# A change to a kernel

A Trainium2 kernel in raw Bass. Each change is traced through the code before it is run; then its result is given, and at the end why.

## The inputs

The reference program's inputs, by name, type and shape:

~~~text
L0_attn_x: float32 [2, 1024, 128]
L0_attn_w_down_q: float32 [64, 128]
L0_attn_w_down_kv: float32 [64, 128]
L0_attn_w_up_q: float32 [1024, 64]
L0_attn_w_up_k: float32 [1024, 64]
L0_attn_w_up_v: float32 [1024, 64]
L0_attn_w_out: float32 [128, 1024]
L0_attn_ln_scale: float32 [128]
L0_attn_ln_bias: float32 [128]
L0_ffn_gate_w: float32 [128, 8]
L0_ffn_gate_b: float32 [8]
L0_ffn_w1: float32 [8, 128, 512]
L0_ffn_b1: float32 [8, 512]
L0_ffn_w2: float32 [8, 512, 128]
L0_ffn_b2: float32 [8, 128]
L0_c: float32 [2, 128]
L0_wmod: float32 [128, 768]
~~~

## The kernel

This version passes the check below. Parts that the changes do not touch are left out, as marked.

~~~python
from contextlib import ExitStack
import numpy as np
import concourse.bass as bass
from concourse import mybir
ALU = mybir.AluOpType
ACT = mybir.ActivationFunctionType
AX = mybir.AxisListType
F32 = mybir.dt.float32
F32R = mybir.dt.float32r
I32 = mybir.dt.int32
P = 128
B, S, D = 2, 1024, 128
H, DH, LAT = 16, 64, 64
NT = B * S // P
TB = S // P
HP = H // 2
NPAIR = B * HP
HALF = 512
QUART = 256
NSTEP = 2 * TB
NGRP = NSTEP // 2
NMAX = 2 * TB
# ... lines 23 to 34 stand in the diff
WIDE_UNITS = [(1, 0), (0, 0), (1, 1), (0, 1)]
def ge(eng, sem, value):
    if value > 0:
        eng.wait_ge(sem, value)
def build(nc, t, out):
    ctx = ExitStack()
    with ctx:
        def sb(name, shape, dt=F32):
            return ctx.enter_context(nc.sbuf_tensor(name, shape, dt))
        def pb(name, shape=(P, HALF), dt=F32):
# ... lines 45 to 53 stand in the diff
        ck = sb("ck", [P, B * S], F32R)
        c_all = sb("c_all", [P, NT, LAT])
        ident = sb("ident", [P, P])
        ones = sb("ones", [P, 64])
        wmod_sb = sb("wmod_sb", [P, 6 * D])
        wd_sb = sb("wd_sb", [P, 2, 2 * LAT])
        c_col = sb("c_col", [P, B])
        c_e = sb("c_e", [P, 3, B])
        c_rep = sb("c_rep", [P, B, P])
        mod = sb("mod", [P, B, 6, D])
        lns = sb("lns", [P, 2])
        bst = sb("bst", [P, NT, 6])
        mv = sb("mv", [P, NT, 2])
# ... lines 67 to 86 left out
        k_hi = sb("k_hi", [P, 3, S], F32R)
        k_lo = sb("k_lo", [P, 3, S], F32R)
        hi_of, lo_of = (q_hi, k_hi), (q_lo, k_lo)
        one_row = sb("one_row", [P, P], F32R)
        neg_row = sb("neg_row", [P, 2, S], F32R)
        probs = sb("probs", [P, 4, 2, HALF])
        mx = sb("mx", [P, 2, 2, TB])
        nm = sb("nm", [P, 2, 2, 4], F32R)
        den = sb("den", [P, HALF])
        denc = sb("denc", [P, 2, 2, 4])
        rc = sb("rc", [P, 2, 2, 4])
        rc_col = sb("rc_col", [P, 2, 8])
        head_row = sb("head_row", [P, 2])
# ... lines 100 to 106 stand in the diff
        xs_dram = [nc.dram_tensor(f"xs_dram{b}", [NSL * P, ROW], F32, kind="Internal").ap() for b in range(B)]
        flat = lambda a: a.rearrange("p a n -> p (a n)")
        p_flat = probs[:].rearrange("p s h n -> p (s h n)")
        wuv_sb = w_first[0:64, 0:H * LAT].rearrange("p (h l) -> p h l", h=H)
        wo_sb = p_flat[0:64, 0:H * D].rearrange("p (h d) -> p h d", h=H)
        g_tmp, g_abs = [probs[:, 2 + n, 0, :].rearrange("p (b m d) -> p b m d", b=B, m=2) for n in range(2)]
# ... lines 113 to 134 stand in the diff
        rev = sb("rev", [P, E])
        thr = sb("thr", [P, TB])
        tix = sb("tix", [P, NSL])
# ... lines 138 to 140 left out
        cmp3 = sb("cmp3", [P, E, NSL])
        tcount = sb("tcount", [P, NSL])
        slot = sb("slot", [P, NT], I32)
        token = sb("token", [P, B * NSL], I32)
        eid = sb("eid", [P, B * NSL], I32)
        ps_s = pb("ps_s", (P, 4, HALF))
        ps_m = pb("ps_m", (P, 2, HALF))
        ps_o = pb("ps_o")
        ps_x = pb("ps_x")
        signals = {
# ... lines 151 to 204 left out
            "out_product": "half a pair's share of the output (tensor)",
# ... lines 206 to 211 left out
            "norm2": "second block input: batch 0's (gpsimd), then batch 1's by halves (vector)",
            "norm2_T": "half of it transposed (tensor)",
            "norm2_features": "and in SBUF (scalar)",
            "logit_product": "a batch's logits (tensor)",
            "logits": "biased, less their maximum (vector)",
            "logit_exp": "their exponentials (scalar)",
            "counts": "running counts of the experts' tokens (vector)",
            "counts_before": "summed over partitions (tensor)",
            "weighted": "a batch's tokens times their score (vector)",
            "slots": "first a batch's slots, then its tiles' experts (vector)",
            "slots_T": "a tile of slots transposed (tensor)",
            "slots_in": "and in SBUF (scalar, then vector)",
            "hidden_product": "a tile's hidden layer (tensor)",
# ... lines 225 to 234 stand in the diff
            sem(n) for n in ("c_in", "wmod_in", "lns_in", "down_in", "rot_in", "vo_in", "gatew_in")]
        x_in = [sem(f"x_in{b}") for b in range(B)]
        up_in = sem("up_in")
# ... lines 238 to 248 stand in the diff
            return NSTEP * p + st + 1
        def n_add(p, st):
# ... lines 251 to 254 left out
        def n_part(p, half):
            return 2 * p + half + 1
# ... lines 257 to 272 left out
        def unit_columns(q, u):
            if q < 2:
                w, half = WIDE_UNITS[u]
                return w, slice(half * HALF, (half + 1) * HALF)
# ... lines 277 to 284 left out
            return n_unit(q, max(need))
        def max_tile(n):
# ... lines 287 to 293 stand in the diff
        V_BANK = [ps_m[:, 0, :], ps_m[:, 0, :]]
        U_BANKS = [(ps_s[:, 0, :], ps_s[:, 1, :]), (ps_s[:, 2, :], ps_s[:, 3, :]), (ps_m[:, 0, :], ps_m[:, 1, :]), (ps_o[:], ps_x[:])]
# ... lines 296 to 301 stand in the diff
            return ps_s[:, 2 * (n % 2):2 * (n % 2) + 2, :] if q == 0 else ps_m[:]
        @block.tensor
        def _(pe):
            pe.wait_ge(s["cond_wide"], 1)
            pe.wait_ge(wmod_in, 16)
            for b in range(B):
                for n in range(2):
                    nc.tensor.matmul(ps_s[:, 2 * b + n, 0:3 * D], c_rep[:, b, :], wmod_sb[:, n * 3 * D:(n + 1) * 3 * D],
                                     start=True, stop=True).then_inc(s["mod_product"], 1)
            def folded():
                pe.wait_ge(vo_in, 32)
                for n, bank in enumerate((ps_m[:, 1, :], ps_o[:])):
# ... lines 314 to 369 left out
            def score(p, st):
# ... lines 371 to 378 left out
                if 0 < p < LAST and st in (11, 15):
                    pe.wait_ge(s["out_added"], n_part(p - 1, st == 15))
                if p == LAST and st == 13:
                    pe.wait_ge(s["out_added"], n_part(p - 1, 0))
# ... lines 383 to 424 left out
            def last_outputs(half):
                pe.wait_ge(s["sums_copied"], n_part(LAST, half))
                if half == 0:
                    pe.wait_ge(s["inverses"], n_den(LAST, 0))
                pe.wait_ge(s["out_added"], n_part(LAST, half) - 1)
# ... lines 430 to 434 left out
                ins.then_inc(s["out_product"], 1)
            def outputs(p, half, bank):
                pe.wait_ge(s["divided"], n_part(p, half))
                if p % HP == 0 and half == 0:
                    pe.wait_ge(s["g_gated"], p // HP + 1)
# ... lines 440 to 442 left out
                ins.then_inc(s["out_product"], 1)
# ... lines 444 to 492 left out
            def counts_before(b):
# ... lines 494 to 496 left out
                nc.tensor.matmul(count_bank[b][:, E:2 * E], ones_sq[:], last_tile, start=True, stop=True).then_inc(s["counts_before"], 1)
            for p in range(NPAIR):
                for g in range(NGRP):
# ... lines 500 to 535 left out
                    elif p > 0:
                        if g in (0, 4, 6):
                            pe.wait_ge(s["probs"], n_step(p, 2 * g + 1))
                        if g == 0:
                            denominators(p - 1, ps_s[:, 2, :])
                        if g == 4:
                            outputs(p - 1, 0, ps_s[:, 3, :])
                        if g == 6:
                            outputs(p - 1, 1, ps_s[:, 3, :])
            pe.wait_ge(s["probs"], NSTEP * NPAIR)
            den_steps(NSTEP - 2)
            pv(LAST, NSTEP - 2)
# ... lines 548 to 558 stand in the diff
                    pe.wait_ge(s["slots"], 2 * (k // (NA * GS)) + 2)
                    pe.wait_ge(weights_in, 16 * E)
                expert[k] = pe.value_load(eid[0:1, k:k + 1], min_val=0, max_val=E - 1)
                pe.wait_ge(s["slots_in"], k + 1)
                pe.wait_ge(expert_in[i], 16 * (k // (2 * GS) + 1))
                ge(pe, s["hidden"], k - 1)
                for c in range(4):
                    ins = nc.tensor.matmul(ps_s[:, i % 2, c * P:(c + 1) * P], w1_sb[i][:, c * P:(c + 1) * P], xT[i % 2],
                                           start=True, stop=True)
# ... lines 568 to 579 stand in the diff
            for k in range(NG * GS):
                up_e(k % (2 * GS), k)
                if k == T_LOG:
                    logits(1)
                if k + 1 < NG * GS and k + 1 != NA * GS:
                    slots_T((k + 1) % (2 * GS), k + 1)
                if k and k != NA * GS:
                    down_e((k - 1) % (2 * GS), k - 1)
                if k == NA * GS - 1:
                    down_e(k % (2 * GS), k)
                    slots_T((k + 1) % (2 * GS), k + 1)
                if k in T_FEAT:
                    h2_features(1, T_FEAT.index(k))
# ... lines 593 to 596 left out
        def _(act):
            act.wait_ge(c_in, 16)
            nc.scalar.activation(c_e[:, 0, :], c_col[:], ACT.Exp, scale=-1.0).then_inc(s["cond_exp"], 1)
# ... lines 600 to 604 left out
            for n in range(4):
                act.wait_ge(s["mod_product"], n + 1)
                dst = mod[:, n // 2, 3 * (n % 2):3 * (n % 2) + 3, :].rearrange("p a d -> p (a d)")
                nc.scalar.copy(dst, ps_s[:, n, 0:3 * D]).then_inc(s["mod_copied"], 1)
            def normalised(dst, src, n):
                act.wait_ge(s["inv_ready"], n + 1)
                for k in range(TB, NT):
                    ins = nc.scalar.activation(dst[:, k, :], src[:, k, :], ACT.Identity, bias=shift[:, k - TB:k - TB + 1],
                                               scale=sd[:, 0, k:k + 1])
# ... lines 614 to 617 left out
            def folded_out():
                for n, bank in enumerate((ps_m[:, 1, :], ps_o[:])):
                    act.wait_ge(s["g_product"], n + 1)
                    nc.scalar.copy(g_raw[:, n * HALF:(n + 1) * HALF], bank).then_inc(s["g_copied"], 1)
            def features(g):
# ... lines 623 to 625 left out
                nc.scalar.activation(hT[:, g * HALF:(g + 1) * HALF], T_BANK[g], ACT.Identity,
                                     bias=lns[:, 1:2], scale=lns[:, 0:1]).then_inc(s["features"], 1)
            def latent_upper(n):
# ... lines 629 to 631 left out
                nc.scalar.copy((cq, ck)[w][:, c:c + HALF], C_BANK[n]).then_inc(s["latent_hi"], 1)
                if n >= 4:
                    nc.scalar.copy(latent_raw[n - 4], C_BANK[n][64:128, :]).then_inc(s["latent_copied"], 1)
            def values_out(b):
                act.wait_ge(s["value_product"], b + 1)
                nc.scalar.copy(c_all[:, TB * b:TB * b + TB, :].rearrange("p a l -> p (a l)"), V_BANK[b]).then_inc(s["values"], 1)
            def upper(q, u):
# ... lines 639 to 642 left out
                nc.scalar.copy(hi_of[w][:, q % 3, c], unit_banks(q, u)[0]).then_inc(s["upper"], 1)
            def expo(p, st):
# ... lines 645 to 650 left out
                nc.scalar.activation(probs[:, st % 4, :, :], ps_s[:, 2 * (st % 2):2 * (st % 2) + 2, :], ACT.Exp,
                                     scale=SCALE).then_inc(s["probs"], 1)
            def o_out(p, half):
                act.wait_ge(s["sums"], NSTEP * p + TB * half + TB)
                ge(act, s["out_product"], n_part(p, half) - (2 if half else 4))
                nc.scalar.copy(ou[:, buf(p, half), :], ps_o[:]).then_inc(s["sums_copied"], 1)
            def den_out(p, bank, half=0):
# ... lines 658 to 660 left out
                nc.scalar.copy(den[:], bank).then_inc(s["den_read"], 1)
# ... lines 662 to 665 left out
            def up_copy(u):
# ... lines 667 to 669 left out
                nc.scalar.copy(turn_b[u], swapped).then_inc(s["up_copied"], 1)
            def upper_1(u):
                w, c = unit_columns(1, u)
                act.wait_ge(s["pool_rotated"], u + 1)
                nc.scalar.copy(hi_of[w][:, 1, c], turn_a[u]).then_inc(s["pool_upper"], 1)
            root(3)
            normalised(h0, x_sb, 0).then_inc(s["norm1"], 1)
# ... lines 677 to 697 left out
            def h2_rows(tiles):
                act.wait_ge(s["inv2_ready"], 1)
                for k in tiles:
                    ins = nc.scalar.activation(h2[:, k, :], x_sb[:, k, :], ACT.Identity, bias=shift[:, k:k + 1],
                                               scale=sd[:, 0, k:k + 1])
                ins.then_inc(s["norm2_rows"], 1)
            def h2T_out(b, g):
                act.wait_ge(s["norm2_T"], 2 * b + g + 1)
                nc.scalar.copy(h2T[:, g * HALF:(g + 1) * HALF], ps_m[:, g, :] if b else ps_x[:]).then_inc(s["norm2_features"], 1)
# ... lines 707 to 733 left out
            def hidden(i, k):
                act.wait_ge(s["hidden_product"], k + 1)
                ge(act, s["y_product"], k - 1)
                for c in range(4):
                    ins = nc.scalar.activation(hid[i % 2][:, c * P:(c + 1) * P], ps_s[:, i % 2, c * P:(c + 1) * P], ACT.Relu,
                                               bias=b1_sb[i][:, c:c + 1])
                ins.then_inc(s["hidden"], 1)
            def slots_out(i, k):
                act.wait_ge(s["slots_T"], k + 1)
                ge(act, s["hidden_product"], k - 1)
# ... lines 744 to 750 stand in the diff
                    slots_out((k + 1) % (2 * GS), k + 1)
                hidden(k % (2 * GS), k)
                if 0 < k <= T_DVE:
                    y_out((k - 1) % (2 * GS), k - 1)
                if k in T_FEAT:
                    h2T_out(1, T_FEAT.index(k))
                if k == T_LOG:
                    exp_logits(1)
            for k in range(NA * GS, NG * GS):
                hidden(k % (2 * GS), k)
        @block.gpsimd
        def _(pool):
            V = nc.gpsimd
            V.memset(ident[:], 0.0).then_inc(s["pool_step"], 1)
            pool.wait_ge(s["pool_step"], 1)
            V.affine_select(out=ident[:], in_=ident[:], compare_op=ALU.not_equal, fill=1.0, base=0,
                            pattern=[[-1, P]], channel_multiplier=1).then_inc(s["tables"], 1)
            V.memset(ones_sq[:], 1.0)
# ... lines 769 to 776 stand in the diff
                            pattern=[[1, P]], channel_multiplier=-1)
            V.iota(rev[:], [[-1, E]], base=E, channel_multiplier=0, allow_small_or_imprecise_dtypes=True)
            V.iota(thr[:], [[P, TB]], base=0, channel_multiplier=0, allow_small_or_imprecise_dtypes=True)
            V.iota(tix[:], [[1, NSL]], base=0, channel_multiplier=0,
                   allow_small_or_imprecise_dtypes=True).then_inc(s["tables"], 1)
            def split(q):
# ... lines 783 to 785 left out
                tiles = lambda a: a.rearrange("p w a c -> p (w a) c")
                hi, lo, whole = tiles(wh[:, q % 2, :, :, :]), tiles(wl[:, q % 2, :, :, :]), tiles(wu[:])
                one = ones_sq[:].unsqueeze(1).to_broadcast([P, 4, P])
                V.tensor_tensor(hi, whole, one, ALU.mult).then_inc(s["weights_split"], 1)
# ... lines 790 to 795 left out
            def gated(b):
                pool.wait_ge(s["g_copied"], 2)
                pool.wait_ge(s["value_product"], b + 1)
                V.tensor_tensor(g_all[:, b, :, :], g_raw.rearrange("p (j d) -> p j d", d=D),
                                mod[:, b, 2:3, :].to_broadcast([P, HP, D]), ALU.mult).then_inc(s["g_gated"], 1)
            def residual(b, step):
                tb = slice(b * TB, (b + 1) * TB)
                if step == 0:
                    pool.wait_ge(s["tile_norm_1" if b else "tile_norm"], TB)
                    V.tensor_tensor(h0[:, tb, :], h0[:, tb, :], wide(b, 2), ALU.mult).then_inc(s["residual"], 1)
                else:
                    pool.wait_ge(s["residual"], 2 * b + 1)
                    V.tensor_tensor(x_sb[:, tb, :], x_sb[:, tb, :], h0[:, tb, :], ALU.add).then_inc(s["residual"], 1)
            def modulate(step):
# ... lines 810 to 815 left out
                V.tensor_tensor(hb, hb, wide(1, 1 - step), (ALU.mult, ALU.add)[step]).then_inc(s["modulated"], 1)
# ... lines 817 to 820 left out
            def latent_lower(n):
# ... lines 822 to 825 left out
                V.tensor_tensor(dst, latent_raw[n - 4], dst.bitcast(F32), ALU.subtract).then_inc(s["latent_lo"], 1)
            def turn_1(u):
# ... lines 828 to 832 left out
                V.tensor_tensor(a, a, cos_sb[:, c], ALU.mult).then_inc(s["pool_turned"], 1)
                V.tensor_tensor(b, b, sin_sb[:, c], ALU.mult).then_inc(s["pool_turned"], 1)
                pool.wait_ge(s["pool_turned"], 2 * u + 2)
                V.tensor_tensor(a, a, b, ALU.add).then_inc(s["pool_rotated"], 1)
# ... lines 837 to 849 left out
            def add(p, st):
                half, kt = divmod(st, TB)
                pool.wait_ge(s["probs"], n_step(p, st))
                if kt == 1:
                    first = probs[:, (st - 1) % 4, :, :]
                    ge(pool, s["den_product"], n_den(p + half - 2))
                else:
                    first = acc[:, buf(p, half), :, :]
                    pool.wait_ge(s["added"], n_add(p, st) - 1)
                V.tensor_tensor(acc[:, buf(p, half), :, :], first, probs[:, st % 4, :, :], ALU.add).then_inc(s["added"], 1)
            def inverse_root_0():
# ... lines 861 to 867 left out
                V.tensor_tensor(shift[:], mv[:, 0:TB, 0], v, ALU.mult).then_inc(step, 1)
                pool.wait_ge(step, 3)
                V.tensor_tensor(shift[:], zero[:, 0:TB], shift[:], ALU.subtract).then_inc(s["inv2_ready"], 1)
            def modulate_2(step):
# ... lines 872 to 876 left out
                V.tensor_tensor(hb, hb, wide(0, 4 - step), (ALU.mult, ALU.add)[step]).then_inc(s[("norm2_scaled", "norm2")[step]], 1)
            def inverse_root(half):
                v = sd[:, 0, TB + 4 * half:TB + 4 * half + 4]
# ... lines 880 to 886 stand in the diff
                    nc.gpsimd.indirect_dma_start(out=xs_dram[b], out_offset=bass.IndirectOffsetOnAxis(ap=slot[:, k:k + 1], axis=0),
                                                 in_=h0_row[:, k, :], in_offset=None).then_inc(scattered, 16)
            for p in range(LAST):
                for st in range(NSTEP):
                    if st % TB:
                        add(p, st)
                    if st == 0 and p == HP + 2:
                        inverse_root_0()
                    if st == 0 and p in (HP + 3, HP + 4):
                        modulate_2(p - HP - 3)
# ... lines 897 to 901 left out
                        pool.wait_ge(s["latent_lo"], p + 4)
                    if st == 0 and p < 4:
# ... lines 904 to 945 stand in the diff
            V = nc.vector
            def then(ins):
                seq[0] += 1
                ins.then_inc(s["vector_step"], 1)
                dve.wait_ge(s["vector_step"], seq[0])
# ... lines 951 to 967 left out
            def inverse(tiles, n):
# ... lines 969 to 971 left out
                if n >= 3:
                    V.scalar_tensor_tensor(out=shift[:], in0=mv[:, ts, 0], scalar=-1.0, in1=sd[:, 0, ts],
                                           op0=ALU.mult, op1=ALU.mult).then_inc(s["inv_ready"], 1)
# ... lines 975 to 993 left out
            normalise(h0, x_sb, T0).then_inc(s["norm0"], 1)
# ... lines 995 to 1011 left out
            def turn(q, u):
# ... lines 1013 to 1016 left out
                V.tensor_tensor(straight, straight, cos_sb[:, c], ALU.mult).then_inc(s["turned"], 1)
                part = tmp[:, 0:c.stop - c.start]
                ge(dve, s["rotated"], n - 1)
                V.tensor_tensor(part, swapped, sin_sb[:, c], ALU.mult).then_inc(s["turned"], 1)
                dve.wait_ge(s["turned"], 2 * n)
                V.tensor_tensor(straight, straight, part, ALU.add).then_inc(s["rotated"], 1)
# ... lines 1023 to 1041 left out
            V.tensor_scalar_add(mod[:, :, 1:5:3, :], mod[:, :, 1:5:3, :], 1.0).then_inc(s["mod_scales"], 1)
# ... lines 1043 to 1046 left out
            V.scalar_tensor_tensor(out=gates, in0=g_tmp, scalar=-1.0, in1=gates,
                                   op0=ALU.add, op1=ALU.mult).then_inc(s["gates"], 1)
# ... lines 1049 to 1068 left out
            def divide(p, half):
# ... lines 1070 to 1072 left out
                V.tensor_tensor(o, o, rr[:, half, :], ALU.mult).then_inc(s["divided"], 1)
            def out_add(p, half, bank):
                dve.wait_ge(s["out_product"], n_part(p, half))
                if p % HP == 0 and half == 0:
                    dve.wait_ge(s["residual"], 2 * (p // HP) + 2)
                k = (p // HP) * TB + 4 * half
                xt = x_sb[:, k:k + 4, :]
                V.tensor_tensor(xt, xt, bank.rearrange("p (t d) -> p t d", d=D), ALU.add).then_inc(s["out_added"], 1)
# ... lines 1081 to 1083 left out
            def out_add_last(half):
                dve.wait_ge(s["out_product"], n_part(LAST, half))
# ... lines 1086 to 1094 left out
                ins.then_inc(s["out_added"], 1)
                dve.wait_ge(s["out_added"], n_part(LAST, half))
# ... lines 1097 to 1109 left out
            def block_out(half):
                tiles = T1[4 * half:4 * half + 4]
# ... lines 1112 to 1119 left out
                V.tensor_tensor(h2[:, ts, :], h2[:, ts, :], wide(3), ALU.add).then_inc(s["norm2"], 1)
# ... lines 1121 to 1125 left out
            def judge(b):
                r = [by_tok(rt[b][:, n, :]) for n in range(8)]
                dve.wait_ge(s["logit_product"], b + 1)
                if b == 0:
                    dve.wait_ge(gatew_in, 32)
                    dve.wait_ge(s["tables"], 2)
                then(V.tensor_tensor(r[2], by_tok(logit_bank[b][:, 0:TB * E]), row(gb_sb[:]), ALU.add))
                then(V.reduce_max(rs[:, 0, :], r[2], AX.X))
                V.tensor_tensor(r[0], r[2], tok(rs[:, 0, :]), ALU.subtract).then_inc(s["logits"], 1)
            def choose(b):
                r = [by_tok(rt[b][:, n, :]) for n in range(8)]
                dve.wait_ge(s["logit_exp"], b + 1)
                then(V.reduce_sum(rs[:, 1, :], r[1], AX.X))
                then(V.reciprocal(rs[:, 2, :], rs[:, 1, :]))
                then(V.tensor_tensor(r[3], r[1], tok(rs[:, 2, :]), ALU.mult))
                then(V.reduce_max(rs[:, 3, :], r[3], AX.X))
                then(V.tensor_tensor(r[4], r[3], tok(rs[:, 3, :]), ALU.is_equal))
                then(V.tensor_tensor(r[4], r[4], row(rev[:]), ALU.mult))
                then(V.reduce_max(rs[:, 4, :], r[4], AX.X))
                then(V.tensor_tensor(r[5], r[4], tok(rs[:, 4, :]), ALU.is_equal))
                then(V.scalar_tensor_tensor(out=r[6], in0=r[5], scalar=-2.0, in1=r[3], op0=ALU.mult, op1=ALU.add))
                then(V.reduce_max(rs[:, 5, :], r[6], AX.X))
                then(V.tensor_tensor(r[7], r[6], tok(rs[:, 5, :]), ALU.is_equal))
                then(V.tensor_tensor(r[7], r[7], row(rev[:]), ALU.mult))
                then(V.reduce_max(rs[:, 6, :], r[7], AX.X))
                then(V.tensor_tensor(rs[:, 7, :], rs[:, 6, :], rs[:, 4, :], ALU.is_lt))
                then(V.scalar_tensor_tensor(out=rs[:, 7, :], in0=rs[:, 5, :], scalar=0.0, in1=rs[:, 7, :],
                                            op0=ALU.is_gt, op1=ALU.mult))
                V.tensor_tensor(rs[:, 5, :], rs[:, 5, :], rs[:, 7, :], ALU.mult)
                V.tensor_tensor(rs[:, 6, :], rs[:, 6, :], rs[:, 7, :], ALU.mult)
                then(V.tensor_scalar(rs[:, 8, :], rs[:, 7, :], -1.0, 1.0, ALU.mult, ALU.add))
                V.tensor_tensor(rs[:, 9, :], rs[:, 3, :], rs[:, 8, :], ALU.mult)
                then(V.tensor_tensor(rs[:, 4, :], rs[:, 4, :], rs[:, 8, :], ALU.mult))
                V.tensor_tensor(rs[:, 10, :], rs[:, 9, :], rs[:, 5, :], ALU.add)
                then(V.tensor_tensor(rs[:, 11, :], rs[:, 4, :], rs[:, 6, :], ALU.add))
                one_hot, count = rt[b][:, 8, :], rt[b][:, 9, :]
                then(V.tensor_tensor(by_exp(one_hot), rev[:].unsqueeze(2).to_broadcast([P, E, TB]),
                                     rs[:, 11, :].unsqueeze(1).to_broadcast([P, E, TB]), ALU.is_equal))
                V.tensor_tensor_scan(count, again[:], one_hot, 0.0, ALU.mult, ALU.add).then_inc(s["counts"], 1)
                dve.wait_ge(s["counts"], b + 1)
            def scaled(b):
                for k in range(b * TB, (b + 1) * TB):
                    ins = V.tensor_scalar(xw[:, k, :], h2[:, k, :], rs[:, 10, k - b * TB:k - b * TB + 1], None, ALU.mult)
                ins.then_inc(s["weighted"], 1)
            def find_slots(b):
                one_hot, count, at = rt[b][:, 8, :], rt[b][:, 9, :], rt[b][:, 10, :]
                dve.wait_ge(s["counts_before"], b + 1)
                then(V.tensor_copy(cn[:, 0:2, :].rearrange("p a e -> p (a e)"), count_bank[b][:, 0:2 * E]))
                then(V.tensor_tensor(cmp3[:, :, 0:TB], cn[:, 1, :].unsqueeze(2).to_broadcast([P, E, TB]),
                                     thr[:].unsqueeze(1).to_broadcast([P, E, TB]), ALU.is_gt))
                then(V.reduce_sum(cn[:, 2, :], cmp3[:, :, 0:TB], AX.X))
                then(V.tensor_tensor_scan(cn[:, 3, :], ones_sq[:, 0:E], cn[:, 2, :], 0.0, ALU.mult, ALU.add))
                then(V.tensor_tensor(cn[:, 4, :], cn[:, 3, :], cn[:, 2, :], ALU.subtract))
                then(V.scalar_tensor_tensor(out=cn[:, 5, :], in0=cn[:, 4, :], scalar=float(P), in1=cn[:, 0, :],
                                            op0=ALU.mult, op1=ALU.add))
                then(V.tensor_tensor(by_exp(at), by_exp(count), cn[:, 5, :].unsqueeze(2).to_broadcast([P, E, TB]), ALU.add))
                then(V.tensor_tensor(at, at, one_hot, ALU.mult))
                then(V.reduce_sum(rs[:, 0, :], at.rearrange("p (e t) -> p t e", e=E), AX.X))
                V.tensor_scalar_add(slot[:, b * TB:(b + 1) * TB], rs[:, 0, :], -1.0).then_inc(s["slots"], 1)
                then(V.tensor_tensor(cmp3[:], cn[:, 3, :].unsqueeze(2).to_broadcast([P, E, NSL]),
                                     tix[:].unsqueeze(1).to_broadcast([P, E, NSL]), ALU.is_le))
                then(V.reduce_sum(tcount[:], cmp3[:].rearrange("p e t -> p t e"), AX.X))
                V.tensor_scalar(eid[:, b * NSL:(b + 1) * NSL], tcount[:], float(E - 1), None, ALU.min).then_inc(s["slots"], 1)
                dve.wait_ge(s["slots"], 2 * b + 2)
# ... lines 1190 to 1220 left out
            choose(0)
            recip(p - 1)
            scaled(0)
            find_slots(0)
            divide(p - 1, 0)
            divide(p - 1, 1)
            out_add(p - 1, 0, ps_s[:, 3, :])
            out_add(p - 1, 1, ps_x[:])
            recip_last(0)
            for half in range(2):
                out_add_last(half)
                block_stats(T1[4 * half:4 * half + 4])
                block_norm(T1[4 * half:4 * half + 4])
# ... lines 1234 to 1243 stand in the diff
                V.tensor_copy(xT[i % 2], ps_s[:, 2, 0:P]).then_inc(s["slots_in"], 1)
            def y_out(i, k):
# ... lines 1246 to 1259 stand in the diff
                if k < NG * GS - 1:
                    slots_out((k + 1) % (2 * GS), k + 1)
                if k % GS == 0:
                    token_ids(k // GS)
                if k > NA * GS:
# ... lines 1265 to 1267 left out
        def _(sp):
            def weights(q):
                ge(sp, s["weights_split"], 2 * q)
                sp.dma_start(wu[:], t["wqk"][q % HP]).then_inc(up_in, 16)
# ... lines 1272 to 1279 left out
            def den_cols(p, halves):
                sp.wait_ge(s["den_read"], n_den(p))
                ge(sp, s["inverses"], p)
# ... lines 1283 to 1291 left out
            def inv_spread(p, halves):
                sp.wait_ge(inv_out, 16 * (p + 1))
                for half in halves:
# ... lines 1295 to 1304 stand in the diff
            def tokens(g):
                sp.dma_start(x_sb[:, 4 * g:4 * g + 4, :],
                             t["x"][4 * g * P:4 * (g + 1) * P, :].rearrange("(t p) d -> p t d", p=P)).then_inc(x_in[g // 2], 16)
            sp.dma_start(c_col[:], t["c_t"]).then_inc(c_in, 16)
            tokens(0)
            tokens(1)
# ... lines 1311 to 1314 left out
            tokens(2)
            tokens(3)
# ... lines 1317 to 1320 left out
            weights(1)
            sp.dma_start(gw_sb[:], t["gate_w"]).then_inc(gatew_in, 16)
# ... lines 1323 to 1330 stand in the diff
            max_rows(0, 1)
            weights(3)
            for p in range(NPAIR):
                if p > 0:
                    max_rows(p, 1)
                    if p == LAST:
                        sp.wait_ge(s["rotated"], all_units(LAST))
                        sp.wait_ge(s["weights_split"], 2 * NPAIR)
                        sp.wait_ge(s["g_gated"], B)
# ... lines 1340 to 1342 left out
                    inv_spread(p - 1, (0, 1))
                if p < LAST:
# ... lines 1345 to 1352 stand in the diff
                e = sp.value_load(eid[0:1, k:k + 1], min_val=0, max_val=E - 1)
# ... lines 1354 to 1374 stand in the diff
                if g == NA:
                    sp.wait_ge(s["slots"], 4)
# ... lines 1377 to 1384 stand in the diff
    cos = np.concatenate([np.cos(freqs), np.cos(freqs)], -1)[:, ::2].T
    sin = np.concatenate([np.sin(freqs), np.sin(freqs)], -1)[:, ::2].T
    return (np.ascontiguousarray(np.concatenate([cos] * 4), dtype=np.float32),
            np.ascontiguousarray(np.concatenate([-sin, sin] * 2), dtype=np.float32))
def layout(i):
    def up(w):
        w = np.asarray(w).reshape(HP, 2, DH // 2, 2, LAT).transpose(0, 4, 1, 3, 2)
        w = np.stack([w, w[:, :, :, ::-1]], 2).reshape(HP, LAT, 2, P)
# ... lines 1393 to 1395 left out
    return {
        "x": f(i["L0_attn_x"]).reshape(B * S, D),
# ... lines 1398 to 1423 left out
~~~

## The check

Each version is built for the chip and then run in the instruction-level simulator with its race detector on. The run must end, and the outputs must be finite and agree with the reference within bounds. A version can fail by a data race, a semaphore race, a deadlock, NaN or inf, wrong values, a read of memory that it has not written, or a refusal by the build. The simulator fills memory that was never written with NaN and refuses most reads of bytes that still belong to an earlier tile.

## Change 1, to the kernel above

~~~diff
--- before.py
+++ after.py
@@ -23,12 +23,14 @@
 E, F = 8, 512
 NSL = TB + E - 1
 GS = 3
-NY = 14
+NY = 8
+NR = 4
 NG = B * NSL // GS
 NA = NG // B
 FOLD = H // 2 * D + F // P + D
 WROW = F + F // P + D
-ROW = D + 4
+PAD = 4
+ROW = D + PAD + D
 EPS = 1e-5
 SCALE = 0.125
 UNITS = [(1, 0), (1, 1), (0, 0), (1, 2), (1, 3), (0, 1), (0, 2), (0, 3)]
@@ -45,9 +47,9 @@
             return ctx.enter_context(nc.psum_tensor(name, list(shape), dt))
         def sem(name):
             return ctx.enter_context(nc.semaphore(name))
-        x_sb = sb("x_sb", [P, NT, D])
         h0_row = sb("h0", [P, NT, ROW])
         h0 = h0_row[:, :, 0:D]
+        x_sb = h0_row[:, :, D + PAD:ROW]
         hn = sb("hn", [P, NT, D])
         hT = sb("hT", [P, B * S])
         cq = sb("cq", [P, B * S], F32R)
@@ -100,7 +102,7 @@
         ou = sb("ou", [P, 3, HALF])
         h2T = sb("h2T", [P, S])
         xs_row = sb("xs_row", [P, 2, GS, ROW])
-        moe = sb("moe", [P, 2 * GS + 2, D])
+        moe = sb("moe", [P, 2, D])
         hid_sb = sb("hid_sb", [P, 2, HALF])
         rt_sb = sb("rt_sb", [P, 12, TB * E])
         rd_dram = nc.dram_tensor("rd_dram", [2, 2, HALF], F32, kind="Internal").ap()
@@ -113,22 +115,22 @@
         g_raw = w_first[:, 0:HP * D]
         turn_a = [hid_sb[:, n, :] for n in range(2)] + [rr[:, 0, :], acc[:, 2, 0, :]]
         turn_b = [h2T[:, n * HALF:(n + 1) * HALF] for n in range(2)] + [rr[:, 1, :], acc[:, 2, 1, :]]
-        latent_raw = [moe[:].rearrange("p a d -> p (a d)")[64:128, n * HALF:(n + 1) * HALF] for n in range(2)]
-        latent_raw.append(xs_row[:].rearrange("p g t d -> p (g t d)")[64:128, 0:HALF])
+        latent_raw = [xs_row[:].rearrange("p g t d -> p (g t d)")[64:128, n * HALF:(n + 1) * HALF] for n in range(3)]
         latent_raw.append(rt_sb[:].rearrange("p a d -> p (a d)")[64:128, 0:HALF])
         g_all = hT[:].rearrange("p (b j d) -> p b j d", b=B, d=D)
         h2, xw = hn, h0
         w1_sb = [ring[:, i, 0:F] for i in range(2 * GS)]
         b1_sb = [ring[:, i, F:F + F // P] for i in range(2 * GS)]
         b2_sb = [ring[:, i, F + F // P:WROW] for i in range(2 * GS)]
-        ys = [moe[:, n, :] for n in range(2 * GS)]
-        ys += [c_all[:].rearrange("p t d -> p (t d)")[:, n * D:(n + 1) * D] for n in range(NY - 2 * GS)]
-        xT = [moe[:, 2 * GS + n, :] for n in range(2)]
+        ys = [c_all[:].rearrange("p t d -> p (t d)")[:, n * D:(n + 1) * D] for n in range(NY)]
+        xT = [moe[:, n, :] for n in range(2)]
+        xs = [xs_row[:, n, :, :] for n in range(2)]
+        xs += [hT[:, n * GS * ROW:(n + 1) * GS * ROW].rearrange("p (t d) -> p t d", d=ROW) for n in range(2)]
         hid = [hid_sb[:, n, :] for n in range(2)]
         rt = [rt_sb[:], wmod_sb[:].rearrange("p (a n) -> p a n", a=12)]
         gw_sb = sb("gw_sb", [P, E])
         gb_sb = sb("gb_sb", [P, E])
-        zero = sb("zero", [P, ROW])
+        zero = sb("zero", [P, D + PAD])
         tri = sb("tri", [P, P])
         ones_sq = sb("ones_sq", [P, P])
         half_neg = sb("half_neg", [P, TB])
@@ -225,10 +227,8 @@
             "hidden": "with bias and relu (scalar)",
             "y_product": "a tile's outputs (tensor)",
             "y_copied": "and in SBUF (scalar, from tile T_DVE on vector with b2)",
-            "y_scaled": "times the gate, the first tiles (gpsimd)",
-            "y_scaled_1": "from tile T_DVE on (vector)",
-            "token_ids": "the tokens of a group's slots, batch 0 (gpsimd)",
-            "token_ids_1": "batch 1 (vector)",
+            "finished": "times the gate, plus the tokens' x (vector)",
+            "token_ids": "the tokens of a group's slots (vector)",
         }
         s = {n: sem("s_" + n) for n in signals}
         c_in, wmod_in, lns_in, down_in, rot_in, vo_in, gatew_in = [
@@ -238,11 +238,10 @@
         row_placed = [sem(f"row_placed{n}") for n in range(2)]
         den_cols_in, inv_out, inv_in = sem("den_cols_in"), sem("inv_out"), sem("inv_in")
         zeros_out, scattered = sem("zeros_out"), sem("scattered")
-        group_in = [sem(f"group_in{n}") for n in range(2)]
+        group_in = [sem(f"group_in{n}") for n in range(NR)]
         weights_in = sem("weights_in")
         expert_in = [sem(f"expert_in{n}") for n in range(2 * GS)]
         placed = [sem(f"placed{n}") for n in range(NY)]
-        base_out = [sem(f"base_out{b}") for b in range(B)]
         block = ctx.enter_context(nc.Block())
         LAST = NPAIR - 1
         def n_step(p, st):
@@ -287,7 +286,7 @@
             return 4 * (n // TB) + n % TB // 2, n % 2
         def rows(h):
             return slice(64 * h, 64 * h + 64)
-        T_FEAT, T_LOG, T_CN, T_SCAT, T_DVE = (0, 2), 3, 6, 6, 7
+        T_FEAT, T_LOG, T_CN, T_SCAT, T_DVE = (0, 2), 3, 6, 4, 6
         T_BANK = [ps_s[:, 0, :], ps_s[:, 1, :], ps_m[:, 0, :], ps_m[:, 1, :]]
         C_BANK = [ps_s[:, 2, :], ps_s[:, 3, :], ps_s[:, 0, :], ps_s[:, 1, :],
                   ps_m[:, 0, :], ps_m[:, 1, :], ps_o[:], ps_x[:]]
@@ -296,6 +295,7 @@
         def unit_banks(q, u):
             return U_BANKS[u] if q < 2 else (ps_x[:, 0:QUART], ps_x[:, QUART:HALF])
         last_banks = [(ps_m[:, 0, :], ps_x[:]), (ps_x[:], ps_m[:, 1, :])]
+        Y_BANK = [ps_s[:, 3, :], ps_o[:], ps_x[:]]
         logit_bank = [ps_x[:], ps_m[:, 0, :]]
         count_bank = [ps_x[:], ps_m[:, 1, :]]
         def max_banks(q, n):
@@ -548,11 +548,11 @@
             pv(LAST, NSTEP - 1)
             den_columns(1)
             def slots_T(i, k):
-                g = i // GS
-                if i % GS == 0:
-                    pe.wait_ge(group_in[g % 2], 16 * (k // (2 * GS) + 1))
+                g = k // GS
+                if k % GS == 0:
+                    pe.wait_ge(group_in[g % NR], 16 * (g // NR + 1))
                 ge(pe, s["slots_in"], k)
-                nc.tensor.transpose(ps_s[:, 2, 0:P], xs_row[:, g % 2, i % GS, 0:D], ident[:]).then_inc(s["slots_T"], 1)
+                nc.tensor.transpose(ps_s[:, 2, 0:P], xs[g % NR][:, k % GS, 0:D], ident[:]).then_inc(s["slots_T"], 1)
             expert = {}
             def up_e(i, k):
                 if k % (NA * GS) == 0:
@@ -568,12 +568,13 @@
                 ins.then_inc(s["hidden_product"], 1)
             def down_e(i, k):
                 pe.wait_ge(s["hidden"], k + 1)
-                ge(pe, s["y_copied"], k)
+                ge(pe, s["y_copied"], k - 2)
+                y = Y_BANK[k % 3][:, 0:D]
                 for c in range(4):
-                    ins = nc.tensor.matmul(ps_s[:, 3, 0:D], hid[i % 2][:, c * P:(c + 1) * P],
+                    ins = nc.tensor.matmul(y, hid[i % 2][:, c * P:(c + 1) * P],
                                            w2_all[:, expert[k], c * P:(c + 1) * P], start=(c == 0), stop=(c == 3 and k >= T_DVE))
                 if k < T_DVE:
-                    ins = nc.tensor.matmul(ps_s[:, 3, 0:D], ones_sq[0:1, :], b2_sb[i][0:1, :], start=False, stop=True)
+                    ins = nc.tensor.matmul(y, ones_sq[0:1, :], b2_sb[i][0:1, :], start=False, stop=True)
                 ins.then_inc(s["y_product"], 1)
             slots_T(0, 0)
             last_outputs(1)
@@ -744,7 +745,7 @@
                 nc.scalar.copy(xT[i % 2], ps_s[:, 2, 0:P]).then_inc(s["slots_in"], 1)
             def y_out(i, k):
                 act.wait_ge(s["y_product"], k + 1)
-                nc.scalar.copy(ys[k % NY], ps_s[:, 3, 0:D]).then_inc(s["y_copied"], 1)
+                nc.scalar.copy(ys[k % NY], Y_BANK[k % 3][:, 0:D]).then_inc(s["y_copied"], 1)
             slots_out(0, 0)
             for k in range(NA * GS):
                 if k + 1 < NA * GS:
@@ -769,8 +770,8 @@
             V.memset(half_neg[:], -0.5)
             V.memset(again[:], 1.0).then_inc(s["pool_step"], 1)
             V.memset(zero[:, 0:D], 0.0)
-            V.memset(zero[:, D:ROW].bitcast(I32), 1 << 20).then_inc(s["pool_step"], 1)
-            V.iota(h0_row[:, :, D:ROW].bitcast(I32), [[P, NT], [0, ROW - D]], base=0, channel_multiplier=1)
+            V.memset(zero[:, D:D + PAD].bitcast(I32), 1 << 20).then_inc(s["pool_step"], 1)
+            V.iota(h0_row[:, :, D:D + PAD].bitcast(I32), [[P, NT], [0, PAD]], base=0, channel_multiplier=1)
             pool.wait_ge(s["pool_step"], 3)
             V.memset(again[:].rearrange("p (e t) -> p e t", e=E)[:, :, 0:1], 0.0)
             V.affine_select(out=tri[:], in_=ones_sq[:], compare_op=ALU.is_gt, fill=0.0, base=0,
@@ -880,7 +881,7 @@
                 pool.wait_ge(s["var2_ready"], half + 2)
                 V.tensor_tensor(v, v, half_neg[:, 0:4], ALU.pow).then_inc(s["inv2_ready"], 1)
             def scatter(b):
-                pool.wait_ge(zeros_out, 16 * B)
+                pool.wait_ge(zeros_out, 16 * 2 * B)
                 pool.wait_ge(s["slots"], 2 * b + 1)
                 pool.wait_ge(s["weighted"], b + 1)
                 for k in range(b * TB, (b + 1) * TB):
@@ -904,42 +905,19 @@
                         residual(p // 2, p % 2)
                     if st == 0 and p == 4:
                         gated(1)
-            def token_ids(g):
-                pool.wait_ge(group_in[g % 2], 16 * (g // 2 + 1))
-                V.tensor_copy(token[:, GS * g:GS * g + GS],
-                              xs_row[:, g % 2, :, D].bitcast(I32)).then_inc(s["token_ids"], 1)
             def place(k):
-                if k < NA * GS:
-                    pool.wait_ge(s["token_ids"], k // GS + 1)
-                else:
-                    pool.wait_ge(s["token_ids_1"], k // GS - NA + 1)
-                if k < T_DVE:
-                    pool.wait_ge(s["y_scaled"], k + 1)
-                else:
-                    pool.wait_ge(s["y_scaled_1"], k - T_DVE + 1)
+                pool.wait_ge(s["token_ids"], k // GS + 1)
+                pool.wait_ge(s["finished"], k + 1)
                 nc.gpsimd.indirect_dma_start(out=out, out_offset=bass.IndirectOffsetOnAxis(ap=token[:, k:k + 1], axis=0),
-                                             in_=ys[k % NY], in_offset=None, bounds_check=NT * P - 1, oob_is_err=False,
-                                             compute_op=ALU.add).then_inc(placed[k % NY], 16)
-            def scale(k):
-                pool.wait_ge(s["y_copied"], k + 1)
-                V.tensor_tensor(ys[k], ys[k], mod[:, 0, 5, :], ALU.mult).then_inc(s["y_scaled"], 1)
+                                             in_=ys[k % NY], in_offset=None, bounds_check=NT * P - 1,
+                                             oob_is_err=False).then_inc(placed[k % NY], 16)
             scatter(0)
             inverse_root(0)
-            token_ids(0)
-            token_ids(1)
             inverse_root(1)
-            pool.wait_ge(base_out[0], 16)
             for k in range(NG * GS):
                 if k == T_SCAT:
                     scatter(1)
-                    token_ids(4)
-                if k == NA * GS:
-                    pool.wait_ge(base_out[1], 16)
-                if k < T_DVE:
-                    scale(k)
                 place(k)
-                if k in (1, 4):
-                    token_ids(k // GS + 2)
         @block.vector
         def _(dve):
             seq = [0]
@@ -1234,10 +1212,6 @@
                 block_out(half)
                 if half == 0:
                     recip_last(1)
-            judge(1)
-            choose(1)
-            scaled(1)
-            find_slots(1)
             def slots_out(i, k):
                 dve.wait_ge(s["slots_T"], k + 1)
                 dve.wait_ge(s["hidden_product"], k - 1)
@@ -1246,14 +1220,31 @@
                 dve.wait_ge(s["y_product"], k + 1)
                 ge(dve, placed[k % NY], 16 * (k // NY))
                 y = ys[k % NY]
-                V.tensor_tensor(y, ps_s[:, 3, 0:D], b2_sb[i], ALU.add).then_inc(s["y_copied"], 1)
+                V.tensor_tensor(y, Y_BANK[k % 3][:, 0:D], b2_sb[i], ALU.add).then_inc(s["y_copied"], 1)
+                finish(k)
+            def finish(k):
                 dve.wait_ge(s["y_copied"], k + 1)
-                V.tensor_tensor(y, y, mod[:, k // (NA * GS), 5, :], ALU.mult).then_inc(s["y_scaled_1"], 1)
+                y = ys[k % NY]
+                then(V.tensor_tensor(y, y, mod[:, k // (NA * GS), 5, :], ALU.mult))
+                V.tensor_tensor(y, y, xs[k // GS % NR][:, k % GS, D + PAD:ROW], ALU.add).then_inc(s["finished"], 1)
             def token_ids(g):
-                dve.wait_ge(group_in[g % 2], 16 * (g // 2 + 1))
-                V.tensor_copy(token[:, GS * g:GS * g + GS],
-                              xs_row[:, g % 2, :, D].bitcast(I32)).then_inc(s["token_ids_1"], 1)
+                dve.wait_ge(group_in[g % NR], 16 * (g // NR + 1))
+                V.tensor_copy(token[:, GS * g:GS * g + GS], xs[g % NR][:, :, D].bitcast(I32)).then_inc(s["token_ids"], 1)
+            token_ids(0)
+            token_ids(1)
+            finish(0)
+            finish(1)
+            judge(1)
+            choose(1)
+            finish(2)
+            finish(3)
+            scaled(1)
+            find_slots(1)
+            finish(4)
+            finish(5)
             for k in range(T_DVE, NA * GS):
+                if k % GS == 0:
+                    token_ids(k // GS)
                 y_out(k % (2 * GS), k)
             slots_out(GS, NA * GS)
             for k in range(NA * GS, NG * GS):
@@ -1295,10 +1286,6 @@
                     for h in range(2):
                         sp.dma_start(rr[64 * h:64 * h + 64, half, :],
                                      rd_dram[half, h:h + 1, :].to_broadcast([64, HALF])).then_inc(inv_in, 16)
-            def base(b):
-                sp.wait_ge(s["out_added"], n_part(HP * (b + 1) - 1, 1))
-                sp.dma_start(out[b * S:(b + 1) * S, :].rearrange("(t p) d -> p t d", p=P),
-                             x_sb[:, b * TB:(b + 1) * TB, :]).then_inc(base_out[b], 16)
             def expert_weights(e0, e1):
                 for e in range(e0, e1):
                     sp.dma_start(w2_all[:, e, :], t["expert_w2"][e]).then_inc(weights_in, 16)
@@ -1323,8 +1310,10 @@
             sp.dma_start(gb_sb[:], t["gate_b"].to_broadcast([P, E])).then_inc(gatew_in, 16)
             sp.wait_ge(s["tables"], 2)
             for b in range(B):
-                sp.dma_start(xs_dram[b].rearrange("(t p) d -> p t d", p=P),
-                             zero[:].unsqueeze(1).to_broadcast([P, NSL, ROW])).then_inc(zeros_out, 16)
+                sp.dma_start(xs_dram[b][:, 0:D + PAD].rearrange("(t p) d -> p t d", p=P),
+                             zero[:].unsqueeze(1).to_broadcast([P, NSL, D + PAD])).then_inc(zeros_out, 16)
+                sp.dma_start(xs_dram[b][:, D + PAD:ROW].rearrange("(t p) d -> p t d", p=P),
+                             zero[:, 0:D].unsqueeze(1).to_broadcast([P, NSL, D])).then_inc(zeros_out, 16)
             weights(2)
             sp.wait_ge(s["constants"], 1)
             max_rows(0, 0)
@@ -1345,8 +1334,6 @@
                     max_rows(p + 1, 0)
                 if p + 4 <= LAST:
                     weights(p + 4)
-                if p == HP + 1:
-                    base(0)
             def expert_data(g, par, i):
                 k = g * GS + i
                 ge(sp, s["y_copied"], k - 2 * GS + 1)
@@ -1354,21 +1341,17 @@
                 sp.dma_start(ring[:, par * GS + i, :], t["experts"][e]).then_inc(expert_in[par * GS + i], 16)
             def slots_in(g, par):
                 b, n = divmod(g, NA)
-                ge(sp, s["slots_T"], GS * (g - 1))
-                if g < NA + 2:
-                    ge(sp, s["token_ids"], g - 1)
-                else:
-                    sp.wait_ge(s["token_ids_1"], g - 1 - NA)
+                if g in (2, 3):
+                    sp.wait_ge(s["out_product"], n_part(LAST, 1))
+                ge(sp, s["finished"], GS * (g - 3))
                 sp.wait_ge(scattered, 16 * TB * (b + 1))
                 rows = xs_dram[b][n * (GS * P):(n + 1) * (GS * P), :].rearrange("(t p) d -> p t d", p=P)
-                sp.dma_start(xs_row[:, par, :, :], rows).then_inc(group_in[par], 16)
+                sp.dma_start(xs[g % NR], rows).then_inc(group_in[g % NR], 16)
             def group(g, par):
                 expert_data(g, par, 0)
                 slots_in(g, par)
                 expert_data(g, par, 1)
                 expert_data(g, par, 2)
-                if g == 1:
-                    base(1)
             sp.wait_ge(s["divided"], n_part(LAST - 1, 1))
             sp.wait_ge(s["slots"], 2)
             for g in range(NG):
@@ -1377,8 +1360,6 @@
                 group(g, g % 2)
             for n in range(NY):
                 sp.wait_ge(placed[n], 16 * ((NG * GS - 1 - n) // NY + 1))
-            for b in range(B):
-                sp.wait_ge(base_out[b], 16)
 def tables():
     inv_freq = 1.0 / 10000.0 ** (np.arange(0, DH, 2, dtype=np.float32) / DH)
     freqs = np.outer(np.arange(S, dtype=np.float32), inv_freq)
~~~

### Trace

1. The hunks in order.
 - Constants: NY 14 to 8, new NR = 4, ROW 132 to 260 with PAD = 4.
 - Buffers: `x_sb` becomes columns 132:260 of `h0_row`.
 - `moe` shrinks from 8 to 2 blocks; `latent_raw` moves to `xs_row`; `ys` is all in `c_all`; `xT` is `moe`; `xs` has four slots, two of them in `hT`; `zero` is D + PAD wide.
 - Semaphores: `finished` replaces the scaled signals, `token_ids` is vector's alone, `group_in` is 4, `placed` 8, `base_out` gone.
 - T_SCAT 6 to 4, T_DVE 7 to 6; `Y_BANK` rotates ps_s bank 3, ps_o, ps_x.
 - Tensor: `slots_T` and `down_e`. Scalar: `y_out`. Gpsimd: pad memset and iota, `scatter` wait, `place` without add.
 - Vector: `finish`, `token_ids`, and `judge(1)` to `find_slots(1)` interleaved.
 - Sync: two zero DMAs per batch, `base` removed, new waits in `slots_in`.

2. Space and shapes. `x_sb` frees 16·128·4 = 8192 bytes and `h0_row` grows by 16·128·4 = 8192. `xs_row` grows by 2·3·128·4 = 3072 and `moe` shrinks by 6·128·4 = 3072. `zero` stays at 132 columns. The net is 0. `latent_raw` needs 3·512 = 1536 of 1560 columns in `xs_row`. `ys` needs 8·128 = 1024, exactly `c_all`'s 16·64. `xs[2:4]` needs 1560 of `hT`'s 2048. All fit.

3. Does `out` still get every row, with the base copy and the add removed? `choose` forms one expert index `rs[:, 11, :]` per token, so `one_hot` gives each token one slot. The scattered row holds xw, the token number and x. Padding rows carry 1 << 20, above `bounds_check=NT * P - 1`, and are dropped with `oob_is_err=False`. `finish` adds the x columns, so each row of `out` is written once, as y·gate + x. The lost add is made up.

4. Is x final when scattered? `scatter(b)` waits `weighted`, b + 1. For batch 1, `scaled(1)` follows `dve.wait_ge(s["out_added"], n_part(LAST, half))` for both halves. Batch 0's `scaled(0)` needs h2, built from the finished x; its exact wait lines are partly left out. Later `out_add` calls touch batch 1 tiles only. The iota writes only columns D to D + PAD, so it shares no bytes with the token loads into `x_sb`.

5. Zeros: four DMAs of 16 make 64, and the wait is `16 * 2 * B` = 64. The two column ranges 0:132 and 132:260 cover the row, so rows no token claims are still written. `zero` is filled before gpsimd's second `tables` increment, which sync awaits.

6. Slot ring `xs`. Group g uses slot g % 4 and `group_in[g % NR]` at 16·(g // 4 + 1): g = 0 gives 16, g = 4 gives 32 on slot 0, g = 9 gives 48 on slot 1. Reuse waits `finished` ≥ 3(g − 3): g = 4 needs 3 (tiles 0–2), g = 9 needs 18 (tiles 15–17). `finish` is the last reader; the transpose precedes it through the product, and `token_ids` precedes it on vector. The removed `slots_T` and `token_ids` waits are thus covered.

7. Could `hT` still serve as `g_all` when slot 2 is loaded? The last reader is `last_outputs(1)`, whose final matmul raises `out_product` to 32. `slots_in` for g = 2 and 3 waits n_part(15, 1) = 32. The Trainium skill states that matmuls complete in program order, so this covers all reads.

8. `ys` in `c_all`: scalar's first write, `y_out(0)`, waits `y_product` ≥ 1, from a matmul issued after `pv(LAST, NSTEP - 1)`, so the values have been read. Reuse starts at k = 8 with `placed[0]` ≥ 16, k = 16 with 32, and k = 29 with `placed[5]` ≥ 48. The end waits 64 for n = 0..5 and 48 for n = 6, 7, which is 30 tiles.

9. Banks. `down_e(1)` first takes ps_o, at k = 2. `last_outputs(1)` already waited for `sums_copied` of the last half. `down_e(2)` takes ps_x at k = 3. Could vector still be reading ps_x in `out_add_last(1)`? Tensor ran `h2_features(1, 1)` at the end of k = 2; it transposes h2's second half, whose `norm2` comes after vector's wait on `out_added`. The wait inside `h2_features` is left out, but its data cannot exist earlier. Later reuse waits `y_copied` ≥ k − 2, meaning tile k − 3 is copied. Batch 1's features, logits and counts stay in ps_m. Tensor and a reader therefore meet in no bank.

10. Deadlock trial. Vector issues `finish(0)` and `finish(1)` before `judge(1)`: scalar gives `y_out(0)` at k = 1 and `y_out(1)` at k = 2. Tensor's logits come at k = 3. Scalar does `y_out(2)` and then `exp_logits(1)`, which `judge(1)` feeds. After `choose(1)`, `finish(3)` needs `y_out(3)` at scalar's k = 4. Tensor's k = 6, where T_CN puts the counts, needs ring tile 6 with `y_copied` ≥ 1 and group 2 with no `finished` wait. `find_slots(1)` then proceeds; the call of `counts_before(1)` itself is left out.

11. Gpsimd reaches `scatter(1)` after place(0..3), which need `finished` ≥ 4. Vector does `finish(3)` before `scaled(1)` and `find_slots(1)`, so no cycle arises there. `expert_data` for k = 12 waits `y_copied` ≥ 7, given by vector's `y_out(6)` after `find_slots(1)`. Vector's k = 12 needs place(4), after `scatter(1)`, whose inputs are ready. Group 5 waits `scattered` 256, also fed by that scatter. No cycle closes.

12. Semaphore mixing. Scalar supplies `y_copied` 1–6; vector's seventh follows `finish(5)`, which waits 6. `finished` and `token_ids` have one incrementing engine. Can `scatter(1)` help meet the first 128 of `scattered`? It follows place(3), hence `token_ids(1)`, hence sync's earlier passage of 128. It cannot.

13. Group handling on vector: `token_ids` is called for 0 and 1, then at k = 6, 9, 12, then 15 to 27 in steps of 3, ten in all. `place` waits k // 3 + 1, reaching 10 at the end. `then` inside `finish` orders the multiply before the add.

14. Forecast: no fault was found in the printed lines. The riskiest access is `down_e(2)` into ps_x, closed by `h2_features(1, 1)` coming before it on tensor. Next is the load into `hT`, closed by the wait on `out_product`. What remains is left-out code that may use `x_sb` or these banks in a form not visible. A pass is expected.

Verdict before the run: it passes the check (chance of passing: 82 in 100).

### Result

The version passed the check. It also gave the right result on a Trainium2 chip.

## Why change 1 passed

A near version failed with a data race:

~~~text
PsumBankConflict: PSUM bank conflict (core 0): PE WRITE(ps_s) and the earlier Activation READ(ps_s) both use PSUM bank 3, partitions 0-31, and nothing orders them: the earlier instruction is Activation instruction #502 and engine PE is only synchronized with Activation instructions through #501.
Prior Instruction I-8466 : ACT TensorCopy wait:S[s_y_product]>=1 out=[dt.float32@c_all_set:[[1024, 128], [1, 128]]] in=[dt.float32@ps_s_set+1536:[[2048, 128], [1, 128]]]  update:S[s_y_copied]++1
[cut]
~~~

From that version to this one:

~~~diff
--- before.py
+++ after.py
@@ -296,4 +296,5 @@
             return U_BANKS[u] if q < 2 else (ps_x[:, 0:QUART], ps_x[:, QUART:HALF])
         last_banks = [(ps_m[:, 0, :], ps_x[:]), (ps_x[:], ps_m[:, 1, :])]
+        Y_BANK = [ps_s[:, 3, :], ps_o[:], ps_x[:]]
         logit_bank = [ps_x[:], ps_m[:, 0, :]]
         count_bank = [ps_x[:], ps_m[:, 1, :]]
@@ -568,6 +569,6 @@
             def down_e(i, k):
                 pe.wait_ge(s["hidden"], k + 1)
-                ge(pe, s["y_copied"], k - 3)
-                y = ps_s[:, 3, k % 4 * D:(k % 4 + 1) * D]
+                ge(pe, s["y_copied"], k - 2)
+                y = Y_BANK[k % 3][:, 0:D]
                 for c in range(4):
                     ins = nc.tensor.matmul(y, hid[i % 2][:, c * P:(c + 1) * P],
@@ -745,5 +746,5 @@
             def y_out(i, k):
                 act.wait_ge(s["y_product"], k + 1)
-                nc.scalar.copy(ys[k % NY], ps_s[:, 3, k % 4 * D:(k % 4 + 1) * D]).then_inc(s["y_copied"], 1)
+                nc.scalar.copy(ys[k % NY], Y_BANK[k % 3][:, 0:D]).then_inc(s["y_copied"], 1)
             slots_out(0, 0)
             for k in range(NA * GS):
@@ -1220,5 +1221,5 @@
                 ge(dve, placed[k % NY], 16 * (k // NY))
                 y = ys[k % NY]
-                V.tensor_tensor(y, ps_s[:, 3, k % 4 * D:(k % 4 + 1) * D], b2_sb[i], ALU.add).then_inc(s["y_copied"], 1)
+                V.tensor_tensor(y, Y_BANK[k % 3][:, 0:D], b2_sb[i], ALU.add).then_inc(s["y_copied"], 1)
                 finish(k)
             def finish(k):
~~~

The place where it could most easily have broken is tensor's next second-layer product running while scalar or vector still reads the last one. It holds by `Y_BANK = [ps_s[:, 3, :], ps_o[:], ps_x[:]]` with `ge(pe, s["y_copied"], k - 2)`: the last tile before k in the same bank is k - 3, and k - 2 copies mean that tile k - 3 has been read. In between, tensor writes another bank.

The near version kept four tiles in column slices of one bank, `ps_s[:, 3, k % 4 * D:(k % 4 + 1) * D]`, and waited k - 3. The columns were disjoint, but the bank was the same. The message shows scalar's copy of tile 0 (`S[s_y_product]>=1`, offset 1536) and a PE write in bank 3, with PE synchronized only through #501 while the copy is #502. The write is likely `down_e(1)`, whose wait of 1 - 3 is skipped by `ge`.

The deciding rule is in the message and in the Trainium skill's PSUM page: engines must be ordered by bank and 32-partition quadrant, not by address. The kernel before the change used one bank but waited `ge(pe, s["y_copied"], k)`, so every earlier copy was done. The passing version also ran correctly on the chip; no chip run of the near version is shown.

The trace in hindsight. Step 9 decided it: `y_copied` ≥ k − 2 covers tile k − 3, the last user of the bank. Recounted, k % 3 repeats after three tiles, so this is exact; slot ring, `placed` totals (64 and 48), `out_product` 32 and ten `token_ids` calls also hold. 

Steps 4, 7, 8, 9 and 10 lean on left-out lines: the early waits for h2, the reads in `last_outputs`, the value products, the wait inside `h2_features`, and the call of `counts_before(1)`. The pass settles for the simulator that none of these gave a race or a deadlock in this version, and the chip run gave the right result.

To carry over. When matmul outputs are rotated so that tensor runs ahead of its readers, check that tiles in flight together lie in different PSUM banks, since disjoint columns of one bank still collide, and that the wait covers the last tile in the same bank.
